# A change to a kernel

A Trainium2 kernel in raw Bass. Each change is traced through the code before it is run; then its result is given, and at the end why.

## The inputs

From the reference program:

~~~python
kernel_name = 'mk_macaron_d2_jaxref_r8_0a67de'
~~~

The reference program's inputs, by name, type and shape:

~~~text
L0_attn_hidden_states: float32 [16, 256, 256]
L0_attn_Wq: float32 [256, 1024]
L0_attn_Wk: float32 [256, 1024]
L0_attn_Wv: float32 [256, 2048]
L0_attn_Wg: float32 [256, 2048]
L0_attn_Ws: float32 [256, 1024]
L0_attn_Wo: float32 [2048, 256]
L0_attn_g_norm_weight: float32 [128]
L0_ffn_gate_w: float32 [64, 256]
L0_ffn_w_gate: float32 [64, 256, 128]
L0_ffn_w_up: float32 [64, 256, 128]
L0_ffn_w_down: float32 [64, 128, 256]
L1_attn_Wi: float32 [256, 256]
L1_attn_Wf: float32 [256, 256]
L1_attn_Wg: float32 [256, 256]
L1_attn_Wo: float32 [256, 256]
L1_attn_gnorm_w: float32 [256]
L1_ffn_lut: float32 [16]
L1_ffn_gate_idx: int32 [688, 256]
L1_ffn_up_idx: int32 [688, 256]
L1_ffn_down_idx: int32 [256, 688]
~~~

## The kernel

This version passes the check below. Parts that the changes do not touch are left out, as marked.

~~~python
import itertools
from contextlib import ExitStack
import concourse.bass as bass
from concourse import mybir
F32 = mybir.dt.float32
F32R = mybir.dt.float32r
U32 = mybir.dt.uint32
I32 = mybir.dt.int32
ALU = mybir.AluOpType
ACT = mybir.ActivationFunctionType
AX = mybir.AxisListType
P = 128
D = 256
DC = D // P
B, T = 16, 256
# ... lines 16 to 18 left out
H, DK, DV, M = 16, 64, 128, 64
INTER = 688
NLUT = 16
FT = -(-INTER // P)
FLAST = INTER - (FT - 1) * P
WIDE = DC * H * DV
LCOL = INTER * D // (P * B)
PIECE = 2048
# ... lines 27 to 31 left out
UP_AT = 64
# ... lines 33 to 59 left out
    engine.nop(nofuse=True)
def flat_rows(matrix):
    return matrix.rearrange("a b -> (a b)").rearrange("(p c) -> p c", p=P)
def constants(nc, mem):
    c = {
        "ident": mem.sb("ident", [P, P]),
        "causal": mem.sb("causal", [P, 3, P]),
        "minus_half": mem.sb("minus_half", [P, 8]),
        "earlier": mem.sb("earlier", [P, P]),
# ... lines 69 to 76 left out
    with nc.Block(no_gpsimd_drain=True) as block:
        @block.gpsimd
        def _(pool):
# ... lines 80 to 91 left out
            for k in range(4):
                own = slice(32 * k, 32 * k + 32)
# ... lines 94 to 110 left out
def moe_router(nc, cst, tag, past, x_src, gate_w, rows, fresh, slot_tok, counts, behind=()):
# ... lines 112 to 115 left out
    S = 3
    ZFIRST = 5
    NG = E // 4
    NB = 6
    TRIPLES = (range(0, 3), range(3, 6), range(6, 8), range(8, 11), range(11, 14), range(14, 16))
    with ExitStack() as ctx:
# ... lines 122 to 153 left out
        bank = [mem.ps(f"bank{k}", [P, 512]) for k in range(NB)]
# ... lines 155 to 205 left out
        with nc.Block(no_gpsimd_drain=True) as block:
# ... lines 207 to 324 left out
            def _(dve):
# ... lines 326 to 359 left out
                for j in range(NJ):
# ... lines 361 to 369 left out
                    for u in range(2):
                        dve.wait_ge(maskT[u], j + 1)
                        at = slice((2 * j + u) * P, (2 * j + u + 1) * P)
                        nc.vector.tensor_tensor_scan(cum[:, at], cst["causal"][:, 1, :], psM[u][:, :], 0.0,
                                                     ALU.mult, ALU.add).then_inc(keyed[u], 1)
# ... lines 375 to 380 left out
                for half in range(2):
                    own = slice(half * (NG // 2), (half + 1) * (NG // 2))
                    nc.vector.tensor_tensor(out=reached[:, own, :], in0=cst["slot_row"][:, :].unsqueeze(1).to_broadcast([P, NG // 2, CAP]),
                                            in1=local[:, own, P + 1].unsqueeze(2).to_broadcast([P, NG // 2, CAP]),
                                            op=ALU.is_ge).then_inc(reached_ok, 1)
                    dve.wait_ge(reached_ok, half + 1)
                    for g in range(own.start, own.stop):
                        nc.vector.scalar_tensor_tensor(out=holds[:, g, :], in0=cst["slot_row"][:, :], scalar=passed[:, g:g + 1],
                                                       in1=reached[:, g, :], op0=ALU.is_lt, op1=ALU.mult).then_inc(holds_ok, 1)
                for k in itertools.filterfalse(by_sign, range(4 * len(TRIPLES))):
# ... lines 391 to 395 left out
                    for r in range(n):
                        e = 4 * (first + r) + e4
                        under_slot = nc.vector.scalar_tensor_tensor(out=under[:, rank(k) % 2, r, :], in0=ps[:, r, 0:P], scalar=cst["slot_col"][:, 0:1],
                                                                    in1=cst["causal"][:, 1, :], op0=ALU.is_le, op1=ALU.mult,
# ... lines 400 to 405 left out
                for signed in (by_four[:, 0:split, 1], by_four[:, :, 3]):
                    nc.vector.tensor_scalar(signed, signed, 0.5, float(P // 2), ALU.mult, ALU.add).then_inc(halved, 1)
                nc.vector.tensor_scalar(fill[:, :], tbase[:, :], 0.0, cst["slot_pad"][:, 0:1], ALU.is_equal, ALU.mult).then_inc(filled, 1)
# ... lines 409 to 416 left out
            def _(pe):
                def turn(j):
                    for u in range(2):
# ... lines 420 to 422 left out
                        for h in range(2):
                            for c in range(DC):
                                nc.tensor.transpose(psT[u][:, c, h * P:(h + 1) * P], row[:, j, u, h, c * P:(c + 1) * P],
                                                    cst["ident"][:, :]).then_inc(turned[u], 1)
                def score(j):
                    for u in range(2):
# ... lines 429 to 431 left out
                        for h in range(2):
                            for c in range(DC):
                                mm = nc.tensor.matmul(psL[u][:, h, :], lnT[:, u, c, h * P:(h + 1) * P], gwT[:, c, :],
                                                      start=(c == 0), stop=(c == DC - 1))
                            mm.then_inc(logits[u], 1)
                def occupy(n):
                    for k in range(n):
                        nc.tensor.transpose(psF[:, :], cst["ident"][:, :], cst["ident"][:, :])
                pe.wait_ge(gw_here, 16)
                for c in range(DC):
                    nc.tensor.transpose(psG[:, c, :], gw_in[:, c * P:(c + 1) * P], cst["ident"][0:E, 0:E]).then_inc(gw_turned, 1)
# ... lines 443 to 448 left out
                for j in range(NJ):
                    for u in range(2):
# ... lines 451 to 453 left out
                        nc.tensor.transpose(psM[u][:, :], chosen[:, u, :, :].rearrange("p h e -> p (h e)"),
                                            cst["ident"][:, :]).then_inc(maskT[u], 1)
# ... lines 456 to 463 left out
                nc.tensor.matmul(psG[:, 0, 0:NG], cst["earlier"][:, :], local[:, :, P - 1], start=True, stop=True).then_inc(lo_ps, 1)
                for u in range(2):
                    pe.wait_ge(keyed[u], NJ)
                for k in range(4 * len(TRIPLES)):
# ... lines 468 to 472 left out
                    own = slice(32 * e4, 32 * e4 + 32)
                    for r in range(n):
                        mm = nc.tensor.matmul(ps[:, r, :], holds[own, first + r, :], local[own, first + r, 0:P + 1], start=True, stop=True)
                    mm.then_inc(picked[by_sign(k)], 1)
# ... lines 477 to 480 left out
def moe_experts(nc, cst, tag, past, rows, w_gate, w_up, w_down, slot_tok, stream_a, stream_b, pool_dma, run, wide=None, scales_here=None, turns=None):
    U = 8
    V = 8
    W = 4
    AHEAD = 6
    with ExitStack() as ctx:
# ... lines 487 to 523 left out
        def half_of(h):
            piece = pieces[h // 2]
            at = slice((h % 2) * (PIECE // 2), (h % 2 + 1) * (PIECE // 2))
            return piece["raw"][:, at], piece["high"][:, at], piece["low"][:, at], piece["scale"]
        wgv = w_gate.rearrange("e (c p) f -> e p c f", p=P)
        wuv = w_up.rearrange("e (c p) f -> e p c f", p=P)
        with nc.Block(no_gpsimd_drain=True) as block:
# ... lines 531 to 565 left out
            def _(pe):
                def rows_turned(e):
# ... lines 568 to 571 left out
                    for c in range(DC):
                        nc.tensor.transpose(psX[u][:, c, :], xg[:, e % U, c * P:(c + 1) * P], cst["ident"][:, :]).then_inc(turned[u], 1)
                def hidden(e):
# ... lines 575 to 579 left out
                    for g, w in enumerate((wg, wu)):
                        for c in range(DC):
                            mm = nc.tensor.matmul(psH[u][:, g, :], w[:, e % V, c, :], xgT[:, u, c, :],
                                                  start=(c == 0), stop=(c == DC - 1))
                        mm.then_inc(hid[u], 1)
# ... lines 585 to 590 left out
                def turn_group(k):
# ... lines 592 to 595 left out
                    at = 0
                    for src in srcs:
                        rows, cols = src.shape
                        mm = nc.tensor.transpose(psW[k % 2][0:cols, at:at + rows], src, cst["ident"][0:rows, 0:rows])
                        at += rows
                    mm.then_inc(raw_turned, 1)
# ... lines 602 to 647 left out
            def _(dve):
                def low_part(h):
# ... lines 650 to 653 left out
                    else:
                        dve.wait_ge(scales_here, 16 * 2)
                        nc.vector.scalar_tensor_tensor(out=low, in0=raw, scalar=scale, in1=high, op0=ALU.mult,
                                                       op1=ALU.subtract).then_inc(piece_low, 1)
                def weighted(e):
# ... lines 659 to 662 left out
                    nc.vector.tensor_scalar(y[:, e % W, :], psY[u][:, :], xg[:, k, D + e:D + e + 1], 0.5, ALU.mult, ALU.mult).then_inc(y_ok[u], 1)
# ... lines 664 to 671 left out
                for e in range(E):
# ... lines 673 to 676 left out
                    nc.vector.tensor_tensor(out=hT[:, u, :], in0=psH[u][:, 1, :], in1=sil[:, u, :],
                                            op=ALU.mult).then_inc(gated[u], 1)
# ... lines 679 to 696 left out
def attention(nc, cst, w, tag, past, stream_a, stream_b, x_out, second, zero_row, indices, looked_up):
    HQ = 4
    QPB = H // HQ
    TT = T // P
    NH = HQ // 2
    N = QPB * B
    with ExitStack() as ctx:
# ... lines 704 to 711 left out
        lnT = mem.sb("lnT", [P, 2, DC, T], F32R)
        qT = mem.sb("qT", [P, NH, T])
        kT = mem.sb("kT", [P, NH, T])
        em = mem.sb("em", [P, TT, HQ * M])
        emT = mem.sb("emT", [P, NH, T])
        v = mem.sb("v", [P, 2, TT, HQ * DV])
# ... lines 718 to 724 stand in the diff
        mxs = mem.sb("mxs", [P, TT * HQ])
        sm = mem.sb("sm", [P, TT * HQ])
        es = mem.sb("es", [P, TT * HQ])
        pzT = mem.sb("pzT", [P, NH, T])
        ss = mem.sb("ss", [P, TT * HQ])
        ms = mem.sb("ms", [P, TT * HQ])
        orstd = mem.sb("orstd", [P, TT, HQ])
        o1 = mem.sb("o1", [P, TT, HQ * DV])
        o2 = o1
        oT = mem.sb("oT", [P, 2, HQ, T], F32R)
        index = mem.sb("index", [P, 3, LCOL], I32)
        pick = mem.sb("pick", [P, 3, LCOL])
        found = mem.sb("found", [P, 3, LCOL])
        psA = [mem.ps(f"psA{k}", [P, 512]) for k in range(2)]
        psB = [mem.ps(f"psB{k}", [P, 512]) for k in range(2)]
        psC = [mem.ps(f"psC{k}", [P, 512]) for k in range(2)]
# ... lines 741 to 755 stand in the diff
        bv = stream_b[0:NTOK, :].rearrange("(b t p) d -> b p t d", t=TT, p=P)
        ov = x_out[0:NTOK, :].rearrange("(b t p) d -> b p t d", t=TT, p=P)
        def over_slots(stat):
# ... lines 759 to 764 stand in the diff
                def load(b):
                    if b > 0:
                        sp.wait_ge(xacc_ok, b)
                        sp.wait_ge(ln_ps, b)
                    sp.dma_start(xab[:, 0, :, :], av[b]).then_inc(x_here, 16)
                    sp.dma_start(xab[:, 1, :, :], bv[b]).then_inc(x_here, 16)
# ... lines 771 to 782 left out
                for b in range(B):
                    if b + 1 < B:
                        load(b + 1)
                    for t in range(TT):
                        at = (TT * b + t) * P
                        sp.dma_start(second[at:at + P, :], zero_row).then_inc(zeroed, 16)
# ... lines 789 to 798 left out
            def _(pool):
# ... lines 800 to 802 left out
                def rstd_of_stream(b):
# ... lines 804 to 806 left out
                    nc.gpsimd.tensor_tensor(out=rstd[:, :], in0=ve[:, :], in1=cst["minus_half"][:, 0:TT], op=ALU.pow).then_inc(rstd_ok, 1)
# ... lines 808 to 812 left out
                def look_up(b, codes):
                    for c in codes:
                        if c == 0:
# ... lines 816 to 819 left out
                            nc.gpsimd.tensor_scalar(found[:, :, :], index[:, :, :], 0.0, w["lut"][:, 0:1],
                                                    ALU.is_equal, ALU.mult).then_inc(looked, 1)
                        else:
                            pool.wait_ge(looked, NLUT * b + c)
                            nc.gpsimd.tensor_scalar(pick[:, :, :], index[:, :, :], float(c), w["lut"][:, c:c + 1],
                                                    ALU.is_equal, ALU.mult).then_inc(picked, 1)
# ... lines 826 to 832 left out
                for n in range(N):
# ... lines 834 to 842 left out
                    nc.gpsimd.tensor_tensor(out=flat(orstd[:, :, :]), in0=ms[:, :], in1=cst["minus_half"][:, 0:TT * HQ], op=ALU.pow).then_inc(orstd_ok, 1)
                    pool.wait_ge(orstd_ok, n + 1)
                    pool.wait_ge(o1_ok, TT * n + TT)
                    for a in range(NH):
                        part = o1[:, :, :].rearrange("p t (h v) -> p t h v", v=DV)[:, :, 2 * a:2 * a + 2, :]
                        nc.gpsimd.tensor_tensor(out=part, in0=part, in1=orstd[:, :, 2 * a:2 * a + 2].unsqueeze(3).to_broadcast([P, TT, 2, DV]),
                                                op=ALU.mult).then_inc(o2_ok, 1)
            @block.scalar
            def _(act):
                def copy(out, in_, done, scale=1.0):
                    nc.scalar.activation(out, in_, ACT.Copy, scale=scale).then_inc(done, 1)
                def high_of_stream(b):
# ... lines 855 to 857 left out
                    copy(lnT[:, 0, :, :].rearrange("p c t -> p (c t)"), psC[0], lnTh_ok)
                def value(m, t):
                    act.wait_ge(v_ps, TT * m + t + 1)
                    copy(v[:, m % 2, t, :], psA[m % 2], v_ok)
                def query(m):
                    act.wait_ge(q_ps, m + 1)
                    copy(flat(qT[:, :, :]), psA[1 - m % 2], q_ok, scale=DK ** -0.5)
                def key(m):
                    act.wait_ge(k_ps, m + 1)
                    copy(flat(kT[:, :, :]), psA[m % 2], k_ok)
                def exp_s(m):
                    act.wait_ge(sc_ok, m + 1)
                    nc.scalar.activation(em[:, :, :], em[:, :, :], ACT.Exp).then_inc(em_ok, 1)
# ... lines 871 to 878 stand in the diff
                    act.wait_ge(g_ps, TT * m + t + 1)
                    nc.scalar.activation(tg[:, t, :], psA[(1 - m % 2) if t == 0 else m % 2], ACT.Tanh, scale=0.5).then_inc(th_ok, 1)
                def high_of_output(n):
                    for a in range(NH):
                        act.wait_ge(ot_ps, NH * n + a + 1)
                        copy(oT[:, 0, 2 * a:2 * a + 2, :].rearrange("p a t -> p (a t)"), psD[:, a, :], oth_ok)
# ... lines 885 to 888 left out
                query(0)
                key(0)
                turned_exps(0)
                gate_tanh(0, 0)
                gate_tanh(0, 1)
                for n in range(N):
# ... lines 895 to 900 stand in the diff
                    nc.scalar.activation(ez, ez, ACT.Exp).then_inc(pe_ok, 1)
                    if ahead:
                        query(n + 1)
                    if n > 0:
                        high_of_output(n - 1)
                    if ahead:
                        key(n + 1)
                        turned_exps(n + 1)
                        if (n + 1) % QPB == QPB - 1 and n + 2 < N:
                            high_of_stream((n + 1) // QPB + 1)
                    for t in range(TT):
                        if t == 0:
# ... lines 913 to 919 stand in the diff
                high_of_output(N - 1)
            @block.vector
            def _(dve):
                def moments_of_stream(b):
                    dve.wait_ge(xs_ok, b + 1)
                    for t in range(TT):
# ... lines 926 to 929 left out
                def normalise_stream(b):
                    dve.wait_ge(rstd_ok, b + 1)
                    for t in range(TT):
                        nc.vector.tensor_scalar(ln[:, t, :], xs[:, t, :], mv[:, t, 0:1], rstd[:, t:t + 1],
                                                ALU.subtract, ALU.mult).then_inc(ln_ok, 1)
# ... lines 935 to 938 left out
                def low_of_output(n):
                    for a in range(NH):
                        dve.wait_ge(oth_ok, NH * n + a + 1)
                        nc.vector.tensor_tensor(out=oT[:, 1, 2 * a:2 * a + 2, :].rearrange("p a t -> p (a t)"), in0=psD[:, a, :],
                                                in1=oT[:, 0, 2 * a:2 * a + 2, :].rearrange("p a t -> p (a t)"),
                                                op=ALU.subtract).then_inc(otl_ok, 1)
                def add_output(n):
                    dve.wait_ge(out_ps, n + 1)
                    dve.wait_ge(xacc_ok, n // QPB + 1)
                    if n > 0:
                        dve.wait_ge(acc_ok, n)
                    nc.vector.tensor_tensor(out=xacc[:, :, :].rearrange("p t d -> p (t d)"), in0=psC[0],
                                            in1=xacc[:, :, :].rearrange("p t d -> p (t d)"), op=ALU.add).then_inc(acc_ok, 1)
# ... lines 952 to 968 stand in the diff
                    nc.vector.tensor_tensor_scan(rz[:, a, :], cst["causal"][:, 1, 0:1].to_broadcast([P, T]), part, 0.0, ALU.mult, ALU.add).then_inc(scan_ok, 1)
                def invert(m, a):
                    dve.wait_ge(scan_ok, NH * m + a + 1)
                    nc.vector.reciprocal(rz[:, a, :], rz[:, a, :]).then_inc(rz_ok, 1)
                def squares(n):
                    dve.wait_ge(sq_ok, TT * n + TT)
                    nc.vector.reduce_sum(ss[:, :], sq.rearrange("p (s v) -> p s v", v=DV), axis=AX.X).then_inc(ss_ok, 1)
                    dve.wait_ge(ss_ok, n + 1)
                    dve.wait_ge(es_ok, n + 1)
                    nc.vector.scalar_tensor_tensor(out=ms[:, :], in0=ss[:, :], scalar=4.0 / DV, in1=es[:, :],
                                                   op0=ALU.mult, op1=ALU.add).then_inc(ms_ok, 1)
                moments_of_stream(0)
                normalise_stream(0)
                low_of_stream(0)
                clip(0)
                for a in range(NH):
                    running_sum(0, a)
                for a in range(NH):
# ... lines 987 to 993 stand in the diff
                    dve.wait_ge(ok_ps, n + 1)
                    dve.wait_ge(rz_ok, NH * n + NH)
                    nc.vector.tensor_tensor(out=flat(okn), in0=psC[0], in1=flat(rz[:, :, :]), op=ALU.mult).then_inc(okn_ok, 1)
                    if ahead:
                        clip(n + 1)
                    dve.wait_ge(okb_ps, n + 1)
                    nc.vector.reduce_max(mxs[:, :], psC[1].rearrange("p (s m) -> p s m", m=M), axis=AX.X).then_inc(mx_ok, 1)
                    dve.wait_ge(mx_ok, n + 1)
                    nc.vector.tensor_tensor(out=ez, in0=psC[1].rearrange("p (s m) -> p s m", m=M), in1=over_slots(mxs),
                                            op=ALU.subtract).then_inc(sub_ok, 1)
                    dve.wait_ge(pe_ok, n + 1)
                    nc.vector.reduce_sum(sm[:, :], ez, axis=AX.X).then_inc(sm_ok, 1)
                    dve.wait_ge(sm_ok, n + 1)
                    nc.vector.scalar_tensor_tensor(out=es[:, :], in0=sm[:, :], scalar=4.0 * EPS, in1=sm[:, :],
                                                   op0=ALU.mult, op1=ALU.mult).then_inc(es_ok, 1)
                    if q == 2 and b + 1 < B:
                        normalise_stream(b + 1)
                    if q == 1 and b + 1 < B:
                        moments_of_stream(b + 1)
                    dve.wait_ge(ezt_ps, n + 1)
# ... lines 1014 to 1020 stand in the diff
                        running_sum(n + 1, 1)
                        invert(n + 1, 0)
                        if (n + 1) % QPB == QPB - 1 and n + 2 < N:
                            low_of_stream((n + 1) // QPB + 1)
                        invert(n + 1, 1)
                    dve.wait_ge(ov_ps, n + 1)
                    dve.wait_ge(tg_ok, TT * n + TT)
                    gated_output(n, 1)
                    dve.wait_ge(sq_ok, TT * n + 1)
                    gated_output(n, 0)
                    if ahead:
                        gate(n + 1, 0)
                        gate(n + 1, 1)
# ... lines 1034 to 1040 stand in the diff
            @block.tensor
            def _(pe):
                ident = cst["ident"][:, :]
                def turn_stream(b):
                    pe.wait_ge(ln_ok, TT * b + TT)
                    if b > 0:
                        pe.wait_ge(pzt_ok, QPB * b - 1)
                    for t in range(TT):
                        for c in range(DC):
                            mm = nc.tensor.transpose(psC[0][:, c * T + t * P:c * T + (t + 1) * P], ln[:, t, c * P:(c + 1) * P], ident)
                    mm.then_inc(ln_ps, 1)
                def project(name, dst, m, t, width, ready):
                    at_col = m % QPB * width
                    for c in range(DC):
                        mm = split_matmul(nc, dst, [lnT[:, part, c, t * P:(t + 1) * P] for part in range(2)],
                                          [w[name][part][:, c, at_col:at_col + width] for part in range(2)],
                                          c == 0, c == DC - 1)
                    if ready is not None:
                        mm.then_inc(ready, 1)
                def project_turned(name, dst, m, ready):
                    for a in range(NH):
                        col = (m % QPB * NH + a) * 2 * DK
                        for c in range(DC):
                            mm = split_matmul(nc, dst[:, a * T:(a + 1) * T], [w[name][part][:, c, col:col + 2 * DK] for part in range(2)],
                                              [lnT[:, part, c, :] for part in range(2)], c == 0, c == DC - 1)
                    mm.then_inc(ready, 1)
                def value(m, t):
# ... lines 1068 to 1071 left out
                    else:
                        pe.wait_ge(v_ok, TT * m + 1)
                    project("v", psA[m % 2], m, t, HQ * DV, v_ps)
                def slots(m):
                    if m > 0:
                        pe.wait_ge(tg_ok, TT * m)
                    bank = psA[1 - m % 2]
                    project("s", bank[:, 0:HQ * M], m, 0, HQ * M, None)
                    project("s", bank[:, HQ * M:2 * HQ * M], m, 1, HQ * M, s_ps)
# ... lines 1081 to 1083 left out
                def key(m):
                    pe.wait_ge(v_ok, TT * m + 2)
                    project_turned("k", psA[m % 2], m, k_ps)
                def gate(m, t):
                    if t == 0:
                        pe.wait_ge(q_ok, m + 1)
                    else:
                        pe.wait_ge(k_ok, m + 1)
                    project("g", psA[(1 - m % 2) if t == 0 else m % 2], m, t, HQ * DV, g_ps)
                def turn_exps(m):
                    pe.wait_ge(em_ok, m + 1)
                    for t in range(TT):
# ... lines 1096 to 1125 stand in the diff
                    for a in range(NH):
                        pe.wait_ge(at_ok, HQ * n + 2 * a + 2)
                        for i, (t, j) in enumerate(((0, 0), (1, 0), (1, 1))):
                            for h in (2 * a, 2 * a + 1):
                                r = (h % 2) * M
                                mm = nc.tensor.matmul(psC[0][r:r + M, a * T + t * P:a * T + (t + 1) * P], em[:, j, h * M:(h + 1) * M],
                                                      at[:, h, i * P:(i + 1) * P], start=(j == 0), stop=(j == t))
                    mm.then_inc(ok_ps, 1)
                def turn_back(n):
                    pe.wait_ge(okn_ok, n + 1)
                    pe.wait_ge(et_ok, n + 1)
                    for t in range(TT):
                        for a in range(NH):
                            mm = nc.tensor.transpose(psC[1][:, t * HQ * M + a * P:t * HQ * M + (a + 1) * P], okn[:, a, t * P:(t + 1) * P], ident)
                    mm.then_inc(okb_ps, 1)
                def turn_weights(n):
                    pe.wait_ge(pe_ok, n + 1)
                    for t in range(TT):
                        for a in range(NH):
                            mm = nc.tensor.transpose(psC[0][:, a * T + t * P:a * T + (t + 1) * P],
# ... lines 1146 to 1159 stand in the diff
                        pe.wait_ge(o2_ok, NH * n + a + 1)
                        for h in (2 * a, 2 * a + 1):
                            for t in range(TT):
                                mm = nc.tensor.transpose(psD[:, a, (h % 2) * T + t * P:(h % 2) * T + (t + 1) * P],
                                                         o2[:, t, h * DV:(h + 1) * DV], ident)
                        mm.then_inc(ot_ps, 1)
                def output(n):
                    pe.wait_ge(otl_ok, NH * n + NH)
                    for t in range(TT):
                        for h in range(HQ):
                            mm = split_matmul(nc, psC[0][:, t * D:(t + 1) * D], [oT[:, part, h, t * P:(t + 1) * P] for part in range(2)],
                                              [w["o"][part][:, n % QPB * HQ + h, :] for part in range(2)], h == 0, h == HQ - 1)
                    mm.then_inc(out_ps, 1)
# ... lines 1173 to 1178 left out
                turn_exps(0)
                gate(0, 0)
                gate(0, 1)
                scores_a(0)
                for n in range(N):
                    ahead = n + 1 < N
# ... lines 1185 to 1190 stand in the diff
                    if ahead:
                        value(n + 1, 1)
                        query(n + 1)
                    turn_weights(n)
                    if ahead:
                        turn_exps(n + 1)
                    if n > 0:
                        turn_output(n - 1)
# ... lines 1199 to 1204 stand in the diff
                            turn_stream((n + 1) // QPB + 1)
                        gate(n + 1, 1)
                    over_j(n)
                    if n > 0:
                        pe.wait_ge(lnTl_ok, min((n + 1) // QPB + (2 if (n + 1) % QPB == QPB - 1 else 1), B))
                        output(n - 1)
                    if ahead:
# ... lines 1212 to 1217 left out
def gate_up_groups(w_gu, wguT):
    groups = []
    for c in range(DC):
        cols = slice(c * P, (c + 1) * P)
        whole = [w_gu[k][:, f, cols] for k in range(2) for f in range(FT - 1)]
        tails = [w_gu[0][0:FLAST, FT - 1, cols], w_gu[1][0:UP_AT - FLAST, FT - 1, cols], w_gu[1][0:FLAST, FT - 1, cols]]
        for first in range(0, len(whole), 4):
            srcs = whole[first:first + 4]
            at, end = first * P, (first + len(srcs)) * P
            if end == TAIL:
                srcs, end = srcs + tails, GUW
            groups.append((wguT[:, 0, c, at:end], wguT[:, 1, c, at:end], srcs, 0))
# ... lines 1230 to 1250 left out
def split_matmul(nc, out, lhs, rhs, first, last):
    nc.tensor.matmul(out, lhs[0], rhs[0], start=first, stop=False)
    nc.tensor.matmul(out, lhs[0], rhs[1], start=False, stop=False)
    return nc.tensor.matmul(out, lhs[1], rhs[0], start=False, stop=last)
def closing(nc, cst, tag, past, sources, x_out, wguT, wdT, whT, woT, norm_w):
# ... lines 1256 to 1258 left out
    SEQ = W // T
    with ExitStack() as ctx:
# ... lines 1261 to 1275 left out
        tf, ti, tg, gate, rest, ai, ag, o, osq, pT = (
            mem.sb(n, [P, DC, W]) for n in "tf ti tg gate rest ai ag o osq pT".split())
# ... lines 1278 to 1300 left out
        def rows_of(f):
            return slice(0, P) if f < FT - 1 else slice(UP_AT, UP_AT + FLAST)
        def high_rows(f):
            return slice(0, P if f < FT - 1 else FLAST)
# ... lines 1305 to 1308 left out
        def flat(a):
            return a.rearrange("p c t -> p (c t)")
        with nc.Block() as block:
            @block.sync
            def _(sp):
                def load_first():
                    for k in range(2):
                        half = slice(2 * k, 2 * k + 2)
# ... lines 1317 to 1341 left out
            def _(pool):
# ... lines 1343 to 1345 left out
                def norm(stage, m):
# ... lines 1347 to 1351 left out
                    nc.gpsimd.tensor_tensor(out=rstd[:, stage, :], in0=ve[:, stage, :], in1=cst["minus_half"][:, 0:G],
                                            op=ALU.pow).then_inc(rstd_ok[stage], 1)
                def gates(m):
                    pool.wait_ge(tf_ok, DC * m + DC)
                    pool.wait_ge(o_ok, DC * SEQ * m)
                    nc.gpsimd.tensor_scalar(gate[:, :, :], tf[:, :, :], 0.5, 0.5, ALU.mult, ALU.add).then_inc(gate_ok, 1)
                    nc.gpsimd.tensor_scalar(rest[:, :, :], tf[:, :, :], -0.25, 0.25, ALU.mult, ALU.add).then_inc(rest_ok, 1)
                def values(m):
                    pool.wait_ge(rest_ok, m + 1)
                    pool.wait_ge(ai_ok, DC * m + DC)
                    nc.gpsimd.tensor_tensor(out=rest[:, :, :], in0=ai[:, :, :], in1=rest[:, :, :], op=ALU.mult).then_inc(val_ok, 1)
# ... lines 1363 to 1365 left out
                def norm_of_scan(m):
# ... lines 1367 to 1369 left out
                    nc.gpsimd.tensor_tensor(out=orstd[:, :], in0=ms[:, :], in1=cst["minus_half"][:, 0:G], op=ALU.pow).then_inc(orstd_ok, 1)
# ... lines 1371 to 1373 left out
                nc.gpsimd.tensor_scalar(nwh[:, :], nw[:, :], 0.5, None, ALU.mult).then_inc(nw_ok, 1)
# ... lines 1375 to 1389 left out
            def _(act):
# ... lines 1391 to 1394 left out
                def silu(stage, m, f):
                    act.wait_ge(gate_ps[stage], FT * m + f + 1)
                    bank = pair[ffn_pair(stage, f)][0]
                    nc.scalar.activation(sil[rows_of(f), stage // 2, f % 2, :], bank[0:rows_of(f).stop - rows_of(f).start, :],
# ... lines 1399 to 1403 left out
                def tanhs(m):
# ... lines 1405 to 1407 left out
                    for k, dst, ready, done in ((0, tf, f_ps, tf_ok), (1, ti, i_ps, ti_ok), (0, tg, g_ps, tg_ok)):
                        for c in range(DC):
                            act.wait_ge(ready, DC * m + c + 1)
                            nc.scalar.activation(dst[:, c, :], pair[k][c], ACT.Tanh, scale=0.5).then_inc(done, 1)
                def squares(m):
                    for c in range(DC):
# ... lines 1414 to 1416 left out
                        nc.scalar.activation(osq[:, c, :], o[:, c, :], ACT.Square).then_inc(osq_ok, 1)
                nc.scalar.activation(hT[32:UP_AT, 0, FT - 1, :].rearrange("p (g t) -> p g t", t=P),
                                     cst["ident"][32:UP_AT, :].unsqueeze(1).to_broadcast([UP_AT - 32, G, P]), ACT.Copy,
# ... lines 1420 to 1452 left out
            def _(dve):
                def add_first():
                    for k in range(2):
                        half = slice(2 * k, 2 * k + 2)
# ... lines 1457 to 1471 left out
                def normalise(stage, m):
# ... lines 1473 to 1475 left out
                    for g in range(G):
                        nc.vector.tensor_scalar(ln[:, stage, g, :], x_of[stage][:, m % 2, g, :], mv[:, stage, g, 0:1],
                                                rstd[:, stage, g:g + 1], ALU.subtract, ALU.mult).then_inc(ln_ok[stage], 1)
# ... lines 1479 to 1483 left out
                def gated(stage, m, f):
# ... lines 1485 to 1490 left out
                    bank = pair[ffn_pair(stage, f)][1 if f < FT - 1 else 0]
                    nc.vector.tensor_tensor(out=hs[to, stage // 2, f % 2, :], in0=bank[n, :], in1=sil[n, stage // 2, f % 2, :],
                                            op=ALU.mult).then_inc(h_ok[stage], 1)
# ... lines 1494 to 1499 left out
                def result(stage, m, k):
# ... lines 1501 to 1510 left out
                    nc.vector.scalar_tensor_tensor(out=out.rearrange("p g d -> p (g d)"), in0=psY[k], scalar=0.5,
                                                   in1=x_of[stage][:, m % 2, 2 * k:2 * k + 2, :].rearrange("p g d -> p (g d)"),
                                                   op0=ALU.mult, op1=ALU.add).then_inc(res_ok[stage], 1)
                def gate_inputs(m):
                    for k, t, a, ready, free, done in ((1, ti, ai, ti_ok, val_ok, ai_ok), (0, tg, ag, tg_ok, pT_ok, ag_ok)):
                        if m > 0:
                            dve.wait_ge(free, m if k == 1 else DC * m)
                        for c in range(DC):
                            dve.wait_ge(ready, DC * m + c + 1)
                            nc.vector.scalar_tensor_tensor(out=a[:, c, :], in0=t[:, c, :], scalar=1.0, in1=pair[k][c],
                                                           op0=ALU.add, op1=ALU.mult).then_inc(done, 1)
                def scans(m):
# ... lines 1523 to 1527 left out
                    for c in range(DC):
                        for b in range(SEQ):
                            at = slice(b * T, (b + 1) * T)
                            nc.vector.tensor_tensor_scan(o[:, c, at], gate[:, c, at], rest[:, c, at], 0.0, ALU.mult, ALU.add).then_inc(o_ok, 1)
                def weighted(m):
# ... lines 1533 to 1536 left out
                    for c in range(DC):
                        nc.vector.scalar_tensor_tensor(out=pT[:, c, :], in0=ag[:, c, :], scalar=nwh[:, c:c + 1], in1=o[:, c, :],
                                                       op0=ALU.mult, op1=ALU.mult).then_inc(pT_ok, 1)
                def mean_square(m):
                    dve.wait_ge(ss_ps, m + 1)
                    nc.vector.tensor_scalar(ms[:, :], psT[0][:, 0:G], 1.0 / D, EPS, ALU.mult, ALU.add).then_inc(ms_ok, 1)
                def mixed(m, k):
# ... lines 1544 to 1546 left out
                    for g in (2 * k, 2 * k + 1):
                        dve.wait_ge(out_ps, 2 * m + g // 2 + 1)
                        nc.vector.scalar_tensor_tensor(out=x3[:, m % 2, g, :], in0=psY[g // 2][:, (g % 2) * D:(g % 2 + 1) * D],
                                                       scalar=orstd[:, g:g + 1], in1=x2[:, m % 2, g, :],
                                                       op0=ALU.mult, op1=ALU.add).then_inc(res_ok[MID], 1)
# ... lines 1552 to 1556 left out
                for i in range(U + 3):
                    first, mid, last, done = unit(i, 0), unit(i, 1), unit(i, 2), unit(i, 3)
# ... lines 1559 to 1606 left out
            def _(pe):
# ... lines 1608 to 1614 left out
                def turn(stage, m, sums):
# ... lines 1616 to 1618 left out
                    for c in range(DC):
                        for g in range(G):
                            mm = nc.tensor.transpose(psT[c][:, g * P:(g + 1) * P], ln[:, stage, g, c * P:(c + 1) * P], cst["ident"][:, :])
                    mm.then_inc(ln_ps[stage], 1)
                def product(dst, weights, stage, ready):
                    for c in range(DC):
                        mm = split_matmul(nc, dst, [weights(part, c) for part in range(2)],
                                          [lnT[:, stage, part, c, :] for part in range(2)], c == 0, c == DC - 1)
                    mm.then_inc(ready, 1)
                def gate_up(stage, m, f):
                    banks = pair[ffn_pair(stage, f)]
# ... lines 1630 to 1636 left out
                def down(stage, m, k):
                    pe.wait_ge(h_lo[stage], FT * m + FT - 1)
                    for g in (2 * k, 2 * k + 1):
# ... lines 1640 to 1646 left out
                        for part in range(2):
                            mm = nc.tensor.matmul(dst, hT[0:UP_AT + FLAST, 0, FT - 1, g * P:(g + 1) * P],
# ... lines 1649 to 1653 left out
                def sums(m):
                    pe.wait_ge(osum_ok, m + 1)
                    psT_free(m)
                    for g in range(G):
                        mm = nc.tensor.matmul(psT[0][:, g:g + 1], osq[:, 0, g * P:(g + 1) * P], cst["causal"][:, 1, 0:1],
                                              start=True, stop=True)
                    mm.then_inc(ss_ps, 1)
                def mix(m):
                    pe.wait_ge(pT_ok, DC * m + DC)
                    for k in range(2):
                        for g in (2 * k, 2 * k + 1):
                            for c in range(DC):
                                mm = nc.tensor.matmul(psY[k][:, (g % 2) * D:(g % 2 + 1) * D], pT[:, c, g * P:(g + 1) * P], woT[:, c, :],
# ... lines 1667 to 1725 left out
def macaron(nc, x, Wq, Wk, Wv, Wg, Ws, Wo, g_norm, gate_w, w_gate, w_up, w_down,
            Wi1, Wf1, Wg1, Wo1, gnorm1, lut, gate_idx, up_idx, down_idx, out):
    rows = nc.dram_tensor("rows", [NTOK + P, ROW], F32, kind="Internal").ap()
# ... lines 1729 to 1735 left out
    with ExitStack() as ctx:
# ... lines 1737 to 1739 left out
        cst = constants(nc, mem)
        with ExitStack() as inner:
# ... lines 1742 to 1749 left out
            for name, src in (("q", Wq), ("k", Wk), ("s", Ws), ("v", Wv), ("g", Wg), ("o", Wo)):
# ... lines 1751 to 1753 left out
                for r in range(cut):
                    at = slice(r * PIECE, (r + 1) * PIECE)
# ... lines 1756 to 1816 left out
~~~

## The check

Each version is built for the chip and then run in the instruction-level simulator with its race detector on. The run must end, and the outputs must be finite and agree with the reference within bounds. A version can fail by a data race, a semaphore race, a deadlock, NaN or inf, wrong values, a read of memory that it has not written, or a refusal by the build. The simulator fills memory that was never written with NaN and refuses most reads of bytes that still belong to an earlier tile.

## Change 1, to the kernel above

~~~diff
--- before.py
+++ after.py
@@ -718,7 +718,8 @@
         tg = mem.sb("tg", [P, TT, HQ * DV])
         rz = mem.sb("rz", [P, NH, T])
         at = mem.sb("at", [P, HQ, 3 * P])
-        bt = at
+        bt = at.rearrange("p h i -> p (h i)")[:, 0:HQ * T].rearrange("p (q s i) -> p q s i", q=2, i=P)
+        state = at.rearrange("p h i -> p (h i)")[:, HQ * T:HQ * T + NH * DV].rearrange("p (a v) -> p a v", a=NH)
         sq = mem.sb("sq", [P, TT * HQ * DV])
         okn = sq[:, 0:NH * T].rearrange("p (a t) -> p a t", a=NH)
         ez = sq[:, NH * T:2 * NH * T].rearrange("p (s m) -> p s m", m=M)
@@ -741,15 +742,15 @@
         psD = mem.ps("psD", [P, 2, 512])
         psO = [psD[:, k, :] for k in range(2)]
         first_banks = psB + [psC[1], psO[0]]
-        second_banks = psB + psO
+        psS = psB[0][:, 0:NH * DV]
         names = ("x_here x_out_done xs_ok xacc_ok stats moments shifted rstd_ok ln_ok ln_ps lnTh_ok lnTl_ok "
                  "v_ps v_ok q_ps q_ok k_ps k_ok g_ps th_ok tg_ok s_ps sc_ok em_ok scan_ok rz_ok et_ps et_ok "
-                 "at_ps at_ok ok_ps okn_ok okb_ps mx_ok sub_ok pe_ok sm_ok es_ok ezt_ps pzt_ok bt_ps bt_ok "
+                 "at_ps at_ok ok_ps st_ps st_ok okn_ok okb_ps mx_ok sub_ok pe_ok sm_ok es_ok ezt_ps pzt_ok bt_ps bt_ok "
                  "ov_ps sq_ok ss_ok ms_ok orstd_ok o1_ok o2_ok ot_ps oth_ok otl_ok out_ps acc_ok "
                  "index_here picked looked looked_out zeroed")
         (x_here, x_out_done, xs_ok, xacc_ok, stats, moments, shifted, rstd_ok, ln_ok, ln_ps, lnTh_ok, lnTl_ok,
          v_ps, v_ok, q_ps, q_ok, k_ps, k_ok, g_ps, th_ok, tg_ok, s_ps, sc_ok, em_ok, scan_ok, rz_ok, et_ps, et_ok,
-         at_ps, at_ok, ok_ps, okn_ok, okb_ps, mx_ok, sub_ok, pe_ok, sm_ok, es_ok, ezt_ps, pzt_ok, bt_ps, bt_ok,
+         at_ps, at_ok, ok_ps, st_ps, st_ok, okn_ok, okb_ps, mx_ok, sub_ok, pe_ok, sm_ok, es_ok, ezt_ps, pzt_ok, bt_ps, bt_ok,
          ov_ps, sq_ok, ss_ok, ms_ok, orstd_ok, o1_ok, o2_ok, ot_ps, oth_ok, otl_ok, out_ps, acc_ok,
          index_here, picked, looked, looked_out, zeroed) = (mem.sem(n) for n in names.split())
         av = stream_a[0:NTOK, :].rearrange("(b t p) d -> b p t d", t=TT, p=P)
@@ -759,6 +760,10 @@
             return stat[:, :].unsqueeze(2).to_broadcast([P, TT * HQ, M])
         def flat(a):
             return a.rearrange("p a b -> p (a b)")
+        def read_out(t):
+            return psD[:, :, t * NH * DV:(t + 1) * NH * DV].rearrange("p q (a v) -> p q a v", a=NH)
+        def by_parity(heads):
+            return heads.rearrange("p (a q v) -> p q a v", q=2, v=DV)
         with nc.Block(no_gpsimd_drain=True) as block:
             @block.sync
             def _(sp):
@@ -871,8 +876,11 @@
                 def turned_exps(m):
                     act.wait_ge(scan_ok, NH * m + NH)
                     if m > 0:
-                        act.wait_ge(bt_ps, HQ * m)
+                        act.wait_ge(bt_ps, 2 * m)
                     copy(flat(emT[:, :, :]), psC[1], et_ok)
+                def state_copy(n):
+                    act.wait_ge(st_ps, n + 1)
+                    copy(flat(state), psS, st_ok)
                 def gate_tanh(m, t):
                     if m > 0:
                         act.wait_ge(o1_ok, TT * m)
@@ -895,6 +903,8 @@
                     ahead = n + 1 < N
                     if ahead:
                         value(n + 1, 0)
+                    state_copy(n)
+                    if ahead:
                         exp_s(n + 1)
                         value(n + 1, 1)
                     act.wait_ge(sub_ok, n + 1)
@@ -913,7 +923,7 @@
                             act.wait_ge(ov_ps, n + 1)
                         else:
                             act.wait_ge(o1_ok, TT * n + 1)
-                        nc.scalar.activation(sq[:, t * HQ * DV:(t + 1) * HQ * DV], psD[:, t, :], ACT.Square).then_inc(sq_ok, 1)
+                        nc.scalar.activation(by_parity(sq[:, t * HQ * DV:(t + 1) * HQ * DV]), read_out(t), ACT.Square).then_inc(sq_ok, 1)
                     if ahead:
                         gate_tanh(n + 1, 0)
                         gate_tanh(n + 1, 1)
@@ -952,17 +962,22 @@
                 def clip(m):
                     dve.wait_ge(s_ps, m + 1)
                     nc.vector.tensor_scalar(flat(em[:, :, :]), psA[1 - m % 2], -32.0, 32.0, ALU.max, ALU.min).then_inc(sc_ok, 1)
-                def masked(n, ps_ready, done, banks):
+                def masked_first(m):
                     for h in range(HQ):
-                        dve.wait_ge(ps_ready, HQ * n + h + 1)
-                        nc.vector.tensor_tensor(out=at[:, h, :], in0=banks[h][:, 0:3 * P],
-                                                in1=cst["causal"][:, :, :].rearrange("p a i -> p (a i)"), op=ALU.mult).then_inc(done, 1)
+                        dve.wait_ge(at_ps, HQ * m + h + 1)
+                        nc.vector.tensor_tensor(out=at[:, h, :], in0=first_banks[h][:, 0:3 * P],
+                                                in1=cst["causal"][:, :, :].rearrange("p a i -> p (a i)"), op=ALU.mult).then_inc(at_ok, 1)
+                def masked_second(n):
+                    for p in range(2):
+                        dve.wait_ge(bt_ps, 2 * n + p + 1)
+                        nc.vector.tensor_tensor(out=bt[:, p, :, :], in0=psB[p].rearrange("p (s i) -> p s i", i=P),
+                                                in1=cst["causal"][:, 0, :].unsqueeze(1).to_broadcast([P, HQ, P]), op=ALU.mult).then_inc(bt_ok, 1)
                 def gate(m, t):
                     dve.wait_ge(th_ok, TT * m + t + 1)
                     nc.vector.scalar_tensor_tensor(out=tg[:, t, :], in0=tg[:, t, :], scalar=1.0, in1=psA[(1 - m % 2) if t == 0 else m % 2],
                                                    op0=ALU.add, op1=ALU.mult).then_inc(tg_ok, 1)
                 def gated_output(n, t):
-                    nc.vector.tensor_tensor(out=o1[:, t, :], in0=psD[:, t, :], in1=tg[:, t, :], op=ALU.mult).then_inc(o1_ok, 1)
+                    nc.vector.tensor_tensor(out=by_parity(o1[:, t, :]), in0=read_out(t), in1=by_parity(tg[:, t, :]), op=ALU.mult).then_inc(o1_ok, 1)
                 def running_sum(m, a):
                     dve.wait_ge(et_ps, m + 1)
                     part = psC[1][:, a * T:(a + 1) * T]
@@ -987,7 +1002,7 @@
                     invert(0, a)
                 gate(0, 0)
                 gate(0, 1)
-                masked(0, at_ps, at_ok, first_banks)
+                masked_first(0)
                 for n in range(N):
                     b, q = divmod(n, QPB)
                     ahead = n + 1 < N
@@ -1014,7 +1029,7 @@
                     nc.vector.tensor_tensor(out=flat(pzT[:, :, :]), in0=psC[0], in1=flat(rz[:, :, :]), op=ALU.mult).then_inc(pzt_ok, 1)
                     if n > 0:
                         low_of_output(n - 1)
-                    masked(n, bt_ps, bt_ok, second_banks)
+                    masked_second(n)
                     if ahead:
                         dve.wait_ge(pzt_ok, n + 1)
                         running_sum(n + 1, 0)
@@ -1034,7 +1049,7 @@
                     if n > 0:
                         add_output(n - 1)
                     if ahead:
-                        masked(n + 1, at_ps, at_ok, first_banks)
+                        masked_first(n + 1)
                     squares(n)
                 low_of_output(N - 1)
                 add_output(N - 1)
@@ -1096,30 +1111,47 @@
                         for a in range(NH):
                             mm = nc.tensor.transpose(psC[1][:, a * T + t * P:a * T + (t + 1) * P], em[:, t, a * P:(a + 1) * P], ident)
                     mm.then_inc(et_ps, 1)
-                def causal_scores(lhs, rhs, h, bank, ready):
-                    a, r = h // 2, (h % 2) * DK
-                    nc.tensor.matmul(bank[:, 0:2 * P], lhs[r:r + DK, a, 0:P], rhs[r:r + DK, a, 0:T], start=True, stop=True)
-                    nc.tensor.matmul(bank[:, 2 * P:3 * P], lhs[r:r + DK, a, P:T], rhs[r:r + DK, a, P:T],
-                                     start=True, stop=True).then_inc(ready, 1)
                 def scores_a(m):
                     pe.wait_ge(k_ok, m + 1)
                     pe.wait_ge(q_ok, m + 1)
                     pe.wait_ge(et_ok, m + 1)
                     if m > 0:
-                        pe.wait_ge(bt_ok, HQ * (m - 1) + 2)
+                        pe.wait_ge(bt_ok, 2 * m)
                     for h in range(HQ):
                         if h == 3 and m > 0:
                             pe.wait_ge(o1_ok, TT * m)
                             pe.wait_ge(sq_ok, TT * m)
-                        causal_scores(kT, qT, h, first_banks[h], at_ps)
+                        bank, a, r = first_banks[h], h // 2, (h % 2) * DK
+                        nc.tensor.matmul(bank[:, 0:2 * P], kT[r:r + DK, a, 0:P], qT[r:r + DK, a, 0:T], start=True, stop=True)
+                        nc.tensor.matmul(bank[:, 2 * P:3 * P], kT[r:r + DK, a, P:T], qT[r:r + DK, a, P:T],
+                                         start=True, stop=True).then_inc(at_ps, 1)
+                def state_of_slots(n):
+                    for a in range(NH):
+                        for p in range(2):
+                            h, r = 2 * a + p, p * M
+                            mm = nc.tensor.matmul(psS[r:r + M, a * DV:(a + 1) * DV], em[:, 0, h * M:(h + 1) * M],
+                                                  v[:, n % 2, 0, h * DV:(h + 1) * DV], start=True, stop=True)
+                    mm.then_inc(st_ps, 1)
                 def scores_b(n):
                     pe.wait_ge(pzt_ok, n + 1)
                     pe.wait_ge(et_ok, n + 1)
-                    pe.wait_ge(at_ok, HQ * n + 2)
-                    for h in range(HQ):
-                        if h == 2 and n > 0:
-                            pe.wait_ge(otl_ok, NH * n)
-                        causal_scores(emT, pzT, h, second_banks[h], bt_ps)
+                    pe.wait_ge(st_ok, n + 1)
+                    for a in range(NH):
+                        for t in range(TT):
+                            for p in range(2):
+                                r, own = p * M, slice(t * P, (t + 1) * P)
+                                mm = nc.tensor.matmul(psB[p][:, (a * TT + t) * P:(a * TT + t + 1) * P], emT[r:r + M, a, own], pzT[r:r + M, a, own],
+                                                      start=True, stop=True)
+                                if a == NH - 1 and t == TT - 1:
+                                    mm.then_inc(bt_ps, 1)
+                def state_read(n):
+                    if n > 0:
+                        pe.wait_ge(otl_ok, NH * n)
+                    for a in range(NH):
+                        for p in range(2):
+                            r = p * M
+                            nc.tensor.matmul(psD[:, p, (NH + a) * DV:(NH + a + 1) * DV], pzT[r:r + M, a, P:T], state[r:r + M, a, :],
+                                             start=(a == 0), stop=False, skip_group_check=True)
                 def slots_read(n):
                     if n > 1:
                         pe.wait_ge(acc_ok, n - 1)
@@ -1146,14 +1178,13 @@
                                                      ez[:, t * HQ + 2 * a:t * HQ + 2 * a + 2, :].rearrange("p h m -> p (h m)"), ident)
                     mm.then_inc(ezt_ps, 1)
                 def over_j(n):
-                    if n > 0:
-                        pe.wait_ge(otl_ok, NH * n)
-                    pe.wait_ge(v_ok, TT * n + TT)
-                    pe.wait_ge(bt_ok, HQ * n + HQ)
-                    for h in range(HQ):
-                        for i, (t, j) in enumerate(((0, 0), (1, 0), (1, 1))):
-                            mm = nc.tensor.matmul(psD[:, t, h * DV:(h + 1) * DV], bt[:, h, i * P:(i + 1) * P],
-                                                  v[:, n % 2, j, h * DV:(h + 1) * DV], start=(j == 0), stop=(j == t))
+                    for p in range(2):
+                        pe.wait_ge(bt_ok, 2 * n + p + 1)
+                        for a in range(NH):
+                            for t in range(TT):
+                                h = 2 * a + p
+                                mm = nc.tensor.matmul(psD[:, p, (t * NH + a) * DV:(t * NH + a + 1) * DV], bt[:, p, a * TT + t, :],
+                                                      v[:, n % 2, t, h * DV:(h + 1) * DV], start=False, stop=True, skip_group_check=True)
                     mm.then_inc(ov_ps, 1)
                 def turn_output(n):
                     for a in range(NH):
@@ -1185,6 +1216,7 @@
                     if ahead:
                         value(n + 1, 0)
                     slots_read(n)
+                    state_of_slots(n)
                     if ahead:
                         slots(n + 1)
                     turn_back(n)
@@ -1199,6 +1231,7 @@
                     if ahead:
                         key(n + 1)
                     scores_b(n)
+                    state_read(n)
                     if ahead:
                         gate(n + 1, 0)
                         if (n + 1) % QPB == QPB - 1 and n + 2 < N:
~~~

### Trace

1. Diff inventory, in order.
- `bt` becomes columns 0:1024 of `at` (1536 fp32 columns) as (q, s, i). `state` is columns 1024:1280.
- `second_banks` goes; `psS = psB[0][:, 0:256]`. Semaphores `st_ps` and `st_ok` are added.
- `read_out(t)` is columns 256t:256t+256 of both psD banks; `by_parity` permutes heads to match.
- ACT: `turned_exps` waits `bt_ps` 2m; new `state_copy`, placed between `value(n+1,0)` and `exp_s(n+1)`; the Square reads `read_out(t)`.
- DVE: `masked` splits into `masked_first` and `masked_second`; `gated_output` reads `read_out(t)`.
- PE: `scores_a` waits `bt_ok` 2m; new `state_of_slots` and `state_read`; `scores_b` makes diagonal blocks only; `over_j` accumulates into psD with `start=False`; two calls are added in the loop.

2. Aliasing in `at`. `state` overlaps `at[:, 2, 256:384]` and `at[:, 3, 0:128]`. Can `state_copy(n)` overwrite them before `slots_read(n)` has read them? ACT waits `st_ps` n+1, incremented by the last matmul of `state_of_slots(n)`, which PE issues after `slots_read(n)`. The Trainium skill (TensorE: Matmul & The Clock Gate) states that matmuls start and complete in program order, so the reads are done. `slots_read` had itself waited `at_ok` up to 4n+4. In the other direction, `masked_first(n+1)` rewrites all of `at` after `at_ps`, produced by `scores_a(n+1)`, which needs `bt_ok` 2(n+1) and on PE follows `state_read(n)` and `over_j(n)` (its call site is among the omitted tail lines; `scores_a` at the end of a trip matches DVE's order). Closed by the `at_ps` wait.

3. psB[0] reuse. At n=0, `scores_a(0)` head 0 fills psB[0], and DVE's mask empties it (`at_ok` 1). `state_of_slots(0)` follows `slots_read(0)`, which waited `at_ok` 4. `scores_b(0)` overwrites it only after `pe.wait_ge(st_ok, n + 1)`. Ordered for every n.

4. Inputs of `state_of_slots(n)`. `v[:, n%2, 0]` needs `v_ok` 2n+1; `key(n)` on PE waited `pe.wait_ge(v_ok, TT * m + 2)`. `em` is the exponentiated version because `turn_exps(n)` waited `em_ok`. Could `clip(n+1)` overwrite `em` too early? It waits `s_ps` n+2, raised by `slots(n+1)`, which stands behind `state_of_slots(n)` on PE. Safe. The same `key(n)` wait replaces the `v_ok` wait removed from `over_j`; the removed `otl_ok` wait moved to `state_read`.

5. Row tiles. `scores_b` and `state_read` use K=64 at rows 0 or 64. Parity p fixes both the row and the bank: p=0 goes to psB[0]/psD[:,0], p=1 to psB[1]/psD[:,1]. Within `scores_b` and `state_read`, two row tiles therefore never share a bank. `state_of_slots` has K=128 and output partitions 0:64 or 64:128, which are column tiles.

6. Written bits in psD. `state_read` with a=0 and `start=True` clears all bits of bank p and writes columns 256:384; a=1 finds clear bits and overwrites 384:512. `over_j` for t=0 finds columns 0:256 clear and overwrites; for t=1 it adds. Only `gate` (psA) and `turn_stream` (psC[0]) lie between. The sum is right: `causal[:, 0, :]` masks the diagonal block, and chunk 0 reaches chunk 1 through em-transposed times v, contracted with `pzT`. Heads 2a+p sit at rows 64p of `pzT`, `emT` and `state` alike.

7. Deadlock question. `state_copy(n)` now delays `exp_s(n+1)`. It needs `state_of_slots(n)`, behind only PE `value(n+1,0)` and `slots_read(n)`; neither needs `exp_s(n+1)`. The later chain `key(n+1)` → `v_ok` → ACT `value(n+1,1)` follows `state_copy(n)`. At the last trip, n=N-1, `state_copy` stands outside `if ahead`. No cycle.

8. Counts. `bt_ps` and `bt_ok` rise by 2 a trip; the waits 2m, 2n+p+1 and 2m agree. `emT` is rewritten after `bt_ps` 2m, when `scores_b(m-1)` is complete. `pzT(n+1)` is written after `ezt_ps` n+2, from PE work behind `state_read(n)`.

9. psD readers. The old code gave ACT `psD[:, t, :]` and DVE `psD[:, t, :]`. ACT at t=0 waits `ov_ps` n+1 and squares bank 0. DVE waits `ov_ps` n+1 and `tg_ok`, then runs `gated_output(n, 1)` on bank 1. Then the two swap: ACT t=1 waits `o1_ok` 2n+1, DVE t=0 waits `sq_ok` 2n+1. The cross waits kept the engines in opposite banks.

10. What do these waits protect now? `read_out(0)` is `psD[:, :, 0:256]` and `read_out(1)` is `psD[:, :, 256:512]`; the leading `:` takes both banks. At n=0, once `ov_ps` is 1, ACT reads banks 0 and 1, columns 0:256, all 128 partitions. DVE, after `tg_ok` 2, reads banks 0 and 1, columns 256:512, same partitions. Before this first pair ACT has no `o1_ok` wait for this trip and DVE no `sq_ok` wait. Each walks q outermost, bank 0 then bank 1.

11. Could another wait order that pair? `tg_ok` for trip n came from gates done earlier and says nothing of the Square. ACT's `ov_ps` is a PE event common to both. So nothing orders Square(t=0) and `gated_output(n,1)`. The Trainium skill (PSUM — Partial Sum Buffer) says two engines in one bank × quadrant collide even read against read and at disjoint columns, with wrong data on the chip. The passing code's `act.wait_ge(scan_ok, NH * m + NH)` before ACT copies psC[1], which DVE only reads, separates two readers of a bank in the same way. The suspicion stands, at every n.

12. The second pair, Square(t=1) and `gated_output(n,0)`, has the same shape: after `o1_ok` 2n+1 and `sq_ok` 2n+1 both may run at once in both banks. Writers of psD are still safe: `scores_a` h=3 waits `o1_ok` and `sq_ok` TT*m.

13. Weighing. Arithmetic, aliasing, written bits, semaphore counts and progress all close. The open fault is the ACT/DVE access to both psD banks, unordered from the first trip. It is met at n=0, before any output is compared. The remaining doubt is whether the detector charges read against read. The forecast is a PSUM bank conflict.

Verdict before the run: it fails with a data race (chance of passing: 14 in 100).

### Result

The version failed with a data race.

~~~text
PsumBankConflict: PSUM bank conflict (core 0): DVE READ(a_psD) and the earlier Activation READ(a_psD) both use PSUM bank 6, partitions 0-31, and nothing orders them: the earlier instruction is Activation instruction #278 and engine DVE is only synchronized with Activation instructions through #276.
Prior Instruction I-5949 : ACT Activation wait:S[a_ov_ps]>=1 out=[dt.float32@a_sq_set:[[1024, 128], [128, 2], [256, 2], [1, 128]]] in=[dt.float32@a_psD_set:[[1024, 128], [512, 2], [1, 256]], 0, 1, 0] func=ActivationFunctionType.Square  update:S[a_sq_ok]++1
Current Instruction I-8006 : DVE TensorTensor wait:S[a_tg_ok]>=2 out=[dt.float32@a_o1_set+512:[[1024, 128], [128, 2], [256, 2], [1, 128]]] in=[dt.float32@a_psD_set+256:[[1024, 128], [512, 2], [1, 256]], dt.float32@a_tg_set+512:[[1024, 128], [128, 2], [256, 2], [1, 128]]] op=AluOpType.mult  update:S[a_o1_ok]++1
~~~

## Trying a fix

Step 11 found it: Activation #278 is Square(t=0), I-8006 is `gated_output(0, 1)`, and bank 6 is one of the two that `read_out` spans. The repair must make each call's index select one bank again, so that the existing `o1_ok` and `sq_ok` waits separate the engines.

~~~diff
--- before.py
+++ after.py
@@ -761,8 +761,8 @@
         def flat(a):
             return a.rearrange("p a b -> p (a b)")
-        def read_out(t):
-            return psD[:, :, t * NH * DV:(t + 1) * NH * DV].rearrange("p q (a v) -> p q a v", a=NH)
-        def by_parity(heads):
-            return heads.rearrange("p (a q v) -> p q a v", q=2, v=DV)
+        def read_out(k):
+            return psD[:, k, :].rearrange("p (s v) -> p s v", v=DV)
+        def by_parity(heads, k):
+            return heads.rearrange("p (s q v) -> p q s v", q=2, v=DV)[:, k, :, :]
         with nc.Block(no_gpsimd_drain=True) as block:
             @block.sync
@@ -924,5 +924,5 @@
                         else:
                             act.wait_ge(o1_ok, TT * n + 1)
-                        nc.scalar.activation(by_parity(sq[:, t * HQ * DV:(t + 1) * HQ * DV]), read_out(t), ACT.Square).then_inc(sq_ok, 1)
+                        nc.scalar.activation(by_parity(sq[:, :], t), read_out(t), ACT.Square).then_inc(sq_ok, 1)
                     if ahead:
                         gate_tanh(n + 1, 0)
@@ -978,5 +978,5 @@
                                                    op0=ALU.add, op1=ALU.mult).then_inc(tg_ok, 1)
                 def gated_output(n, t):
-                    nc.vector.tensor_tensor(out=by_parity(o1[:, t, :]), in0=read_out(t), in1=by_parity(tg[:, t, :]), op=ALU.mult).then_inc(o1_ok, 1)
+                    nc.vector.tensor_tensor(out=by_parity(flat(o1[:, :, :]), t), in0=read_out(t), in1=by_parity(flat(tg[:, :, :]), t), op=ALU.mult).then_inc(o1_ok, 1)
                 def running_sum(m, a):
                     dve.wait_ge(et_ps, m + 1)
~~~

ACT takes bank 0 while DVE takes bank 1, and the cross waits order the swap. Each call now covers both time tiles of one parity: block s = 2t + a in psD matches head 2a + p at stride 256. The first Square also writes the `ez` half of `sq`, whose readers finish before `ov_ps`. All outside waits on `sq_ok` and `o1_ok` need whole pairs. The remaining risk is a later fault hidden by this one. Chance of passing: 88 in 100.

The patched version passed the check.

The pass confirms that selecting one bank per call lets the existing waits order the two engines; the patched version was not run on a chip. It cures the fault and adds no wait, and ACT and DVE can still work side by side in opposite banks. The grouping by time tile inside these two reads is given up, but no printed wait needed it: every printed wait on `sq_ok` and `o1_ok` outside the pair counts whole pairs, and left-out lines cannot be checked here. Step 12's pair uses the same lines, so no run tested it alone.

## Why change 1 failed

The Trainium skill's PSUM page gives the rule: two engines that access one bank × quadrant at the same time, read against read and disjoint columns included, raise `PSUM_COLLISION`, and colliding reads mostly get wrong data, so results on the chip can be wrong if the two overlap in time (not run). Before the change `psD[:, t, :]` was one bank per t, so ACT began in bank 0 and DVE in bank 1, and `o1_ok`/`sq_ok` ordered the swap.

The trace in hindsight. Steps 9 to 11 decided it. The run settles the doubt of step 13, since the checker does charge read against read. The second pair of step 12 is real in the printed code, though the message does not name it; the patched version reads one bank per access there too. Step 2 rested partly on "among the omitted tail lines", and step 7 on the left-out first wait of PE `value`; the PE lines behind step 8's `ezt_ps` order are printed. The patched version keeps the aliasing, written bits and `bt_ok` counts of steps 2 to 8, which agrees with their closing in the simulator.

To carry over. When a change re-maps which PSUM bank holds what, recheck every pair of engines whose waits relied on each access staying in one bank: a slice across the bank axis can put two engines in the same bank × quadrant with no wait between them, and they collide there even if both only read and their columns are disjoint.
